# A change to a kernel

A Trainium2 kernel in raw Bass. Each change is traced through the code before it is run; then its result is given, and at the end why.

## The inputs

From the reference program:

~~~python
kernel_name = 'mk_prb_d1_jaxref_r8_32df17'
~~~

The reference program's inputs, by name, type and shape:

~~~text
L0_attn_x: float32 [8, 1024, 128]
L0_attn_W_off: float32 [128, 64]
L0_attn_b_off: float32 [64]
L0_attn_W_attn: float32 [128, 32]
L0_attn_b_attn: float32 [32]
L0_attn_W_out: float32 [128, 128]
L0_attn_b_out: float32 [128]
L0_ffn_router_w: float32 [8, 128]
L0_ffn_expert_bias: float32 [8]
L0_ffn_w1: float32 [8, 256, 128]
L0_ffn_w3: float32 [8, 256, 128]
L0_ffn_w2: float32 [8, 128, 256]
L0_ffn_sw1: float32 [2, 256, 128]
L0_ffn_sw3: float32 [2, 256, 128]
L0_ffn_sw2: float32 [2, 128, 256]
~~~

## The kernel

This version passes the check below. Parts that the changes do not touch are left out, as marked.

~~~python
from contextlib import ExitStack
import numpy as np
import concourse.bass as bass
from concourse import mybir
ALU = mybir.AluOpType
ACT = mybir.ActivationFunctionType
AX = mybir.AxisListType
F32 = mybir.dt.float32
F16 = mybir.dt.float16
I32 = mybir.dt.int32
I16 = mybir.dt.int16
U32 = mybir.dt.uint32
P = 128
BATCH, SEQ = 8, 1024
TOK = BATCH * SEQ
NT = TOK // P
BLK = 512
TPB = BLK // P
NB = TOK // BLK
TPS = SEQ // P
HEADS, POINTS = 8, 4
HP = HEADS * POINTS
E, NSH, HID = 8, 2, 256
NE = E + NSH
CHOICES = 2
PROJ = 2 * HP + E
NQ = 4
RING = 4
STEPS = -(-((CHOICES * TOK + E * (P - 1)) // P) // (2 * RING)) * RING
SLOTS = STEPS * 2 * P
ROWW = 130
CW, DEST = 128, 129
XS = 4096.0
WS = 64.0
EPS = 1e-5
LO16, HI16 = 16, 8
GRP = 8
NG = HP // GRP
W1, W3, W2 = 0, HID, 2 * HID
WCOL = 3 * HID
UNITS = TOK // BLK * NSH * 2
ROUND = 8
ROOT_STEP = 6
ATT = 4
APAIRS = NT // 2
EARLY_ROWS = 3
LOW_END = ROUND * ATT + 4
LAST_LOW = UNITS - 3
GAP_UNIT, SEG_UNIT, TAB_UNIT, TABLE_UNIT, LOGIT_UNIT, SIZE_UNIT, SCATTER_UNIT = 3, 5, 9, 11, 11, 13, 7
def constants():
# ... lines 51 to 59 left out
    return {
# ... lines 61 to 66 left out
        "from_last": wide(E - np.arange(E)).astype(f32),
        "tile": (p[:, None] + P * np.arange(2)[None, :]).astype(f32),
        "dest": np.stack([token, token + TOK], axis=1).astype(np.int32),
        "pad_row": pad,
        "ones32": np.ones((P, P), f32),
    }
def past(t, k):
    return not isinstance(t, int) or t >= k
def pipeline(eng, total, unroll, peel, parts, begin=lambda g: None):
    last = max(lag for lag, _ in parts)
    for s in range(unroll * peel):
        if s % unroll == 0:
            begin(s // unroll)
        for lag, part in parts:
            if s >= lag:
                part((s - lag) // unroll, (s - lag) % unroll)
    if peel < total // unroll:
        with eng.Fori(peel, total // unroll) as g:
            begin(g)
            for r in range(unroll):
                for lag, part in parts:
                    part(g + (r - lag) // unroll, (r - lag) % unroll)
    for s in range(total, total + last):
        if s % unroll == 0:
            begin(s // unroll)
        for lag, part in parts:
            if s - lag < total:
                part((s - lag) // unroll, (s - lag) % unroll)
def low_by_vector(n):
    return SCATTER_UNIT <= n < LOW_END or n >= LAST_LOW
def straight(lo, hi, parts):
    for s in range(lo, hi):
        for lag, part, first, last in parts:
            if first <= s - lag < last:
                part((s - lag) // ROUND, (s - lag) % ROUND)
def rounds(eng, lo, hi, parts):
    with eng.Fori(lo, hi) as g:
        for u in range(ROUND):
            for lag, part, _, _ in parts:
                part(g + (u - lag) // ROUND, (u - lag) % ROUND)
def layer_kernel(nc, x, wall, wproj, bproj, w_out, b_out, const, out, sorted_rows, y_rows):
    with ExitStack() as ctx:
        def sb(name, shape, dt):
            return ctx.enter_context(nc.sbuf_tensor(name, shape, dt))
        def sem(name):
            return ctx.enter_context(nc.semaphore(name))
        pAB = ctx.enter_context(nc.psum_tensor("pAB", [P, 4, 512], F32))
        pA, pB = pAB[:, 0:2, :], pAB[:, 2:4, :]
        pY = ctx.enter_context(nc.psum_tensor("pY", [P, 2, 512], F32))
        pV = ctx.enter_context(nc.psum_tensor("pV", [P, 2, 512], F32))
# ... lines 117 to 130 left out
        units = sb("units", [P, 4, 512], F32)
        silu, hf = units[:, 0:2, :], units[:, 2:4, :]
        xs = units[:].rearrange("p r (j c) -> p r j c", j=TPB)
        h_hi = sb("h_hi", [P, 4, 512], F16)
        h_lo = sb("h_lo", [P, 4, 512], F16)
        c = {}
        hotT = sb("hotT", [P, 2, 8 * P], F16)
        for name, a in const.items():
            c[name] = sb("c_" + name, list(a.shape), a.dtype)
        hot = sb("hot", [P, 2, TPS, NG, LO16, GRP], F16)
        hot_row = hot[:].rearrange("p s t g b h -> p (s t g b h)")
        early = hot_row.bitcast(F32)
        stats = early[:, 0:6 * NT].rearrange("p (t k) -> p t k", k=6)
        st = early[:, 6 * NT:14 * NT].rearrange("p (k t) -> p k t", t=NT)
        rt = early[:, 14 * NT:26 * NT].rearrange("p (k t) -> p k t", t=NT)
        free_hi = whi[:, NSH:, :].rearrange("p e c -> p (e c)").bitcast(F32)
        free_lo = wlo[:, NSH:, :].rearrange("p e c -> p (e c)").bitcast(F32)
        r8 = free_hi[:, 0:6 * NT * E].rearrange("p (k t e) -> p k t e", k=6, t=NT)
        scratch_a = free_lo[:, 0:NT * HP]
        scratch_b = free_hi[:, 0:NT * HP]
        member = free_lo[:, NT * HP:].bitcast(F16)[:, 0:E * NT]
        scan, place = (scratch_a[:, k * E * NT:(k + 1) * E * NT].rearrange("p (e t) -> p e t", e=E) for k in range(2))
        seg = sb("seg", [P, 8, E], F32)
        seg16 = sb("seg16", [P, E], F16)
        segi = sb("segi", [P, 2, E], I32)
        cw = sb("cw", [P, CHOICES, NT], F32)
        slot = sb("slot", [P, CHOICES, NT], I32)
        tab16 = sb("tab16", [P, 2], F16)
        tab_scr = sb("tab_scr", [P, 2, E], F32)
        tab_f = sb("tab_f", [P, 2], F32)
        experts = sb("experts", [1, 2 * P], I32)
        aw = sb("aw", [P, 2, TPB, NG, HI16, GRP], F32)
        aw_row = aw[:].rearrange("p s t g b h -> p (s t g b h)")
        wmax = aw_row[:, 0:2 * NT * HEADS].rearrange("p (k t h) -> p k t h", k=2, h=HEADS)
        fl16 = [free_hi[:, NT * HP:].bitcast(F16), hot_row[:, 0:NT * HP]]
        idx = free_lo[:, NT * HP:].bitcast(I16)
        size = scratch_b.rearrange("p (t k) -> p t k", k=HP)
        whole = scratch_a.bitcast(I32).rearrange("p (t k) -> p t k", k=HP)
        offsets = proj[:, :, 0:HP]
        weight = proj[:, :, HP:2 * HP]
        proj_i16 = proj[:].bitcast(I16)
        ilo, ihi = proj_i16[:, :, 0:HP], proj_i16[:, :, HP:2 * HP]
        table = sb("table", [P, BATCH, 2, HI16 * GRP], F16)
        attn = sb("attn", [P, 2, 8], F32)
        attn_all = sb("attn_all", [P, NT], F32)
        xr = (wraw[:].rearrange("p r c -> p (r c)")[:, 0:RING * 2 * ROWW].bitcast(I32)
              .rearrange("p (r k w) -> p r k w", r=RING, k=2))
        meta = sb("meta", [P, RING, 2, 2], I32)
        xrT = xT[:, 0:2].rearrange("p i s c -> p (i s c)").rearrange("p (r k s c) -> p r k s c", r=RING, k=2, s=2)
        yt = aw_row[:, 0:RING * 2 * P].rearrange("p (r k c) -> p r k c", r=RING, k=2)
        small = sb("small", [P, RING, P], F32)
        vscr = small[:].rearrange("p (t r) c -> p t (r c)", t=2)
        tsel = small[:].rearrange("p r c -> p (r c)").bitcast(F16).rearrange("p (g c) -> p g c", g=BATCH * 2)
        yidx = sb("yidx", [P, RING, 2], I32)
        y_all = [rows[:, :, 0:P].bitcast(F32),
                 xT[:].rearrange("p i s c -> p (i s c)").bitcast(F32).rearrange("p (t c) -> p t c", c=P)]
        rows16 = rows[:].bitcast(F16)
        rows32 = rows[:].bitcast(F32)
        xr16 = xr.bitcast(F16)
        meta32 = meta[:].bitcast(F32)
        pY16, pV16 = pY[:].bitcast(F16), pV[:].bitcast(F16)
        pT16 = pV16[:, 0, 0:4 * P].rearrange("p (k s c) -> p k s c", k=2, s=2)
        pS = pV[:, 1, :].rearrange("p (k s c) -> p k s c", k=2, s=2)
        x_in = [sem(f"x_in{q}") for q in range(NQ)]
        w_in = [sem("w_in0"), sem("w_in1")]
        const_in = sem("const_in")
        pad_out = sem("pad_out")
        w_split_hi = sem("w_split_hi")
        w_split = sem("w_split")
        wp_hi = sem("wp_hi")
        small_split = sem("small_split")
        pool_go = sem("pool_go")
        bo_zero = sem("bo_zero")
        stats_done = sem("stats_done")
        dv = sem("dv")
        var_ready = sem("var_ready")
        root_ready = sem("root_ready")
        xs_ready = sem("xs_ready")
        rows_hi = sem("rows_hi")
        rows_lo = sem("rows_lo")
        turned = sem("turned")
        xt_ready = sem("xt_ready")
        proj_done = sem("proj_done")
        proj_read = sem("proj_read")
        meta_init = sem("meta_init")
        scratch_free = sem("scratch_free")
        gap_ready = sem("gap_ready")
        choice_ready = sem("choice_ready")
        gap_exp = sem("gap_exp")
        cw_ready = sem("cw_ready")
        seg_ready = sem("seg_ready")
        seg_done = sem("seg_done")
        slot_ready = sem("slot_ready")
        tab_ready = sem("tab_ready")
        tab_done = sem("tab_done")
        experts_ready = sem("experts_ready")
        logit_ready = sem("logit_ready")
        clipped = sem("clipped")
        size_ready = sem("size_ready")
        logit_exp = sem("logit_exp")
        tsel_ready = sem("tsel_ready")
        table_done = sem("table_done")
        table_ready = sem("table_ready")
        csum_done = sem("csum_done")
        sorted_in = sem("sorted_in")
        l1 = sem("l1")
        silu_done = sem("silu_done")
        hf_done = sem("hf_done")
        hi_done = sem("hi_done")
        lo_done = sem("lo_done")
        lo_early = sem("lo_early")
        l2 = sem("l2")
        y_read = sem("y_read")
        hot_ready = sem("hot_ready")
        aw_ready = sem("aw_ready")
        hot_turned = sem("hot_turned")
        hotT_ready = sem("hotT_ready")
        v_done = sem("v_done")
        v_read = sem("v_read")
        attn_saved = sem("attn_saved")
        attn_added = sem("attn_added")
        d_in = [sem(f"d_in{r}") for r in range(RING)]
        d_turn = sem("d_turn")
        d_meta = sem("d_meta")
        d_xt = sem("d_xt")
        d_l1 = sem("d_l1")
        d_silu = sem("d_silu")
        d_hf = sem("d_hf")
        d_hi = sem("d_hi")
        d_lo = sem("d_lo")
        d_hturn = sem("d_hturn")
        d_hT = sem("d_hT")
        d_l2 = sem("d_l2")
        d_y = sem("d_y")
        d_out = [sem(f"d_out{r}") for r in range(RING)]
        y_in = [sem(f"y_in{r}") for r in range(4)]
        half_sum = sem("half_sum")
        fin = sem("fin")
        out_done = sem("out_done")
        n_const = len(const) + 4
        x_blk = x.rearrange("b (k p j) c -> (b k) p (j c)", p=P, j=TPB)
        out_blk = out.rearrange("b (k p j) c -> (b k) p (j c)", p=P, j=TPB)
        base_blk = base[:].rearrange("p (i j) c -> p i (j c)", j=TPB)
        sorted_steps = sorted_rows.rearrange("(s k p) w -> s p k w", k=2, p=P)
        y_blk = y_rows.rearrange("(k i p j) c -> k i p j c", k=CHOICES, p=P, j=TPB)
        def wait_low(eng, n, early=False):
            if isinstance(n, int) and n < SCATTER_UNIT:
                eng.wait_ge(lo_done, n + 1)
            elif isinstance(n, int) and n >= LAST_LOW:
                eng.wait_ge(lo_early, n + 1 - LAST_LOW + LOW_END - SCATTER_UNIT)
            elif low_by_vector(n) if isinstance(n, int) else early:
                eng.wait_ge(lo_early, n + (1 - SCATTER_UNIT))
            else:
                eng.wait_ge(lo_done, n + (1 - (LOW_END - SCATTER_UNIT)))
        block = ctx.enter_context(nc.Block())
        @block.sync
        def _(sp):
            for q in range(NQ):
                if q == NQ // 2:
                    sp.wait_ge(const_in, 16 * n_const)
                sp.dma_start(base_blk[:, NB // NQ * q:NB // NQ * (q + 1), :],
                             x_blk[NB // NQ * q:NB // NQ * (q + 1)].rearrange("i p w -> p i w")).then_inc(x_in[q], 16)
            sp.wait_ge(const_in, 16 * n_const)
            sp.dma_start(sorted_rows.rearrange("(t p) w -> p t w", p=P),
                         c["pad_row"][:].unsqueeze(1).broadcast_to([P, 2 * STEPS, ROWW])).then_inc(pad_out, 16)
            with sp.Fori(1, NE // 2) as g:
                for r in range(2):
                    sp.wait_ge(w_split, 2 * g + r - 1)
                    sp.dma_start(wraw[:, r, :], wall[bass.ds(2 * g + r, 1)].rearrange("o p w -> p (o w)")
                                 ).then_inc(w_in[r], 16)
            sp.wait_ge(w_split, NE)
            sp.wait_ge(sorted_in, 16 * CHOICES * NT)
            for r in range(RING):
                sp.dma_start(xr[:, r], sorted_steps[r]).then_inc(d_in[r], 16)
            with sp.Fori(1, STEPS // RING) as g:
                for r in range(RING):
                    sp.wait_ge(d_turn, RING * g + (r + 1 - RING))
                    sp.wait_ge(d_meta, RING * g + (r + 1 - RING))
                    sp.dma_start(xr[:, r], sorted_steps[bass.ds(RING * g + r, 1)].rearrange("o p k w -> p (o k) w")
                                 ).then_inc(d_in[r], 16)
            for r in range(RING):
                sp.wait_ge(d_out[r], 2 * 16 * (STEPS // RING))
            for r in range(4):
                for k in range(CHOICES):
                    sp.dma_start(y_all[k][:, TPB * r:TPB * r + TPB, :], y_blk[k, r]).then_inc(y_in[r], 16)
            with sp.Fori(1, NB // 4) as q:
                for r in range(4):
                    sp.wait_ge(y_in[r], 16 * CHOICES * q)
                    for k in range(CHOICES):
                        sp.dma_start(y_all[k][:, bass.ds(16 * q + 4 * r, TPB), :],
                                     y_blk[k, bass.ds(4 * q + r, 1)].rearrange("o p j c -> p (o j) c")
                                     ).then_inc(y_in[r], 16)
        @block.tensor
        def _(pe):
            pe.wait_ge(const_in, 16 * n_const)
            pe.matmul(pY[:, 1, 0:P], c["ones32"][:], wo[:], start=True, stop=True).then_inc(csum_done, 1)
            def turn(g, r):
                i = 4 * g + r
                pe.wait_ge(rows_lo, i + 1)
                if past(i, 2):
                    pe.wait_ge(xt_ready, i - 1)
                for bank, off in ((pA, 0), (pB, P)):
                    for j in range(TPB):
                        mm = pe.matmul(bank[:, r % 2, j * P:(j + 1) * P],
                                       rows16[:, bass.ds(TPB * i + j, 1), off:off + P].rearrange("p o c -> p (o c)"),
                                       c["ident"][:], start=True, stop=True)
                mm.then_inc(turned, 1)
            def project(g, r):
                i = 4 * g + r
                pe.wait_ge(xt_ready, i + 1)
                if past(i, 2):
                    pe.wait_ge(proj_read, i - 1)
                for j in range(TPB):
                    for m, (s, w) in enumerate(((0, 0), (0, 1), (1, 0), (1, 1))):
                        mm = pe.matmul(pV[:, r % 2, j * PROJ:(j + 1) * PROJ],
                                       xT[:, bass.ds(i, 1), s, j * P:(j + 1) * P].rearrange("p o c -> p (o c)"),
                                       wp[:, w, :], start=(m == 0), stop=(m == 3))
                mm.then_inc(proj_done, 1)
            pe.wait_ge(small_split, 1)
            pipeline(pe, NB, 4, 4, [(0, turn), (1, project)])
            def routing_products(g, u):
                n = ROUND * g + u
# ... lines 353 to 368 left out
            def first_products(b, u):
                n, x, h = 8 * b + u, (u // 2) % 2, u % 2
                if past(n, 2):
                    pe.wait_ge(hf_done, n - 1)
                xi = lambda s: xT[:, bass.ds(2 * b + u // 4, 1), s, :].rearrange("p o c -> p (o c)")
                for bank, col in ((pA, W1), (pB, W3)):
                    w = slice(col + h * P, col + (h + 1) * P)
                    pe.matmul(bank[:, u % 2, :], whi[:, x, w], xi(0), start=True, stop=False)
                    pe.matmul(bank[:, u % 2, :], whi[:, x, w], xi(1), start=False, stop=False)
                    mm = pe.matmul(bank[:, u % 2, :], wlo[:, x, w], xi(0), start=False, stop=True)
                mm.then_inc(l1, 1)
# ... lines 380 to 394 left out
            def turn_hot(g, u):
                m = ROUND * (g - ATT) + u
                if u % 4 == 0:
                    pe.wait_ge(hot_ready, 2 * (g - ATT) + (u // 4 + 1))
                if past(m, 1):
                    pe.wait_ge(hotT_ready, m)
                for k in range(2 * NG):
                    mm = pe.transpose(pV16[:, 0, k * P:(k + 1) * P],
                                      hot[:, u // 4, 2 * (u % 4) + k // NG, k % NG].rearrange("p b h -> p (b h)"),
                                      c["ident"][:])
                mm.then_inc(hot_turned, 1)
            def pick(g, u):
                m = ROUND * (g - ATT) + u
                pe.wait_ge(hotT_ready, m + 1)
                if past(m, 1):
                    pe.wait_ge(v_read, m)
                for k in range(2 * NG):
                    for s in range(2):
                        mm = pe.matmul(pV[:, 1, k * 64:(k + 1) * 64], hotT[:, u % 2, k * P:(k + 1) * P],
                                       table[:, bass.ds(2 * (g - ATT) + u // 4, 1), s, :].rearrange("p o c -> p (o c)"),
                                       start=(s == 0), stop=(s == 1))
                mm.then_inc(v_done, 1)
            pe.wait_ge(w_split, NSH)
            pe.wait_ge(small_split, 2)
            shared = [(0, first_products, 0, UNITS), (3, second_products, 0, UNITS)]
            routing = shared[:1] + [(0, routing_products, 0, UNITS)] + shared[1:]
            both = shared[:1] + [(0, turn_hot, ROUND * ATT, UNITS), (1, pick, ROUND * ATT, UNITS)] + shared[1:]
            straight(0, 2 * ROUND, routing)
            rounds(pe, 2, ATT, shared[:1] + [(3, lambda g, u: second_products(g, u, early=True), 0, UNITS)])
            pe.wait_ge(table_ready, 1)
            straight(ROUND * ATT, ROUND * (ATT + 1), both)
            rounds(pe, ATT + 1, UNITS // ROUND, both)
            straight(UNITS, UNITS + 3, both)
            pe.wait_ge(hotT_ready, APAIRS)
            now = []
            def load_experts(g):
                first = RING * g - 6
                lo = first if past(first, 0) else 0
                n = 8 - (lo - first if isinstance(g, int) else 0)
                _, values = nc.values_load_multi_w_load_instructions(
                    experts[0:1, bass.ds(2 * lo, 2 * n)],
                    engines=(mybir.EngineType.PE,), min_val=NSH, max_val=NE - 1,
                    skip_runtime_bounds_check_because="the table counts 1 to E experts that start at or before a tile")
                now[:] = [None] * (8 - n) + [values[2 * i:2 * i + 2] for i in range(n)]
            def r_turn(g, r):
                pe.wait_ge(d_in[r], 16 * (g + 1))
                if isinstance(g, int) and RING * g + r >= 1:
                    pe.wait_ge(d_xt, RING * g + r)
                for k in range(2):
                    for s in range(2):
                        mm = pe.transpose(pT16[:, k, s, :], xr16[:, r, k, s * P:(s + 1) * P], c["ident"][:])
                mm.then_inc(d_turn, 1)
            def r_first(g, r):
                t = RING * g + r
                if isinstance(g, int):
                    pe.wait_ge(d_xt, t + 1)
                    pe.wait_ge(hf_done, UNITS)
                    if t >= 2:
                        pe.wait_ge(d_hf, t - 1)
# ... lines 454 to 460 left out
            def r_hturn(g, r):
                t = RING * g + r
                pe.wait_ge(d_lo, t + 1)
                if past(t, 1):
                    pe.wait_ge(d_hT, t)
                else:
                    pe.wait_ge(y_read, NB)
                for s, part in enumerate((h_hi, h_lo)):
                    for k in range(4):
                        mm = pe.transpose(pY16[:, s, k * P:(k + 1) * P],
                                          part[:, r % 2, k * P:(k + 1) * P], c["ident"][:])
                mm.then_inc(d_hturn, 1)
            def r_second(g, r):
# ... lines 474 to 490 left out
                mm.then_inc(d_l2, 1)
            pipeline(pe, STEPS, RING, 2, [(6, r_second), (2, r_first), (4, r_hturn), (0, r_turn)], begin=load_experts)
        @block.scalar
        def _(act):
# ... lines 495 to 502 left out
            def split_high(g, r):
                act.wait_ge(w_in[r], 16 * (g + 1))
                nc.scalar.activation(whi[:, bass.ds(2 * g + r, 1), :].rearrange("p o c -> p (o c)"),
                                     wraw[:, r, :], ACT.Copy, scale=WS).then_inc(w_split_hi, 1)
            nc.scalar.activation(bo[0:1, 0, :], bo_raw[:], ACT.Copy, scale=WS).then_inc(wp_hi, 1)
            def root(half):
                part = slice(NT // 2 * half, NT // 2 * (half + 1))
                act.wait_ge(var_ready, half + 1)
                nc.scalar.activation(st[:, 5, part], st[:, 4, part], ACT.Sqrt).then_inc(root_ready, 1)
            root(0)
            def rows_high(g, r):
                i = 4 * g + r
                act.wait_ge(xs_ready, i + 1)
                nc.scalar.copy(rows16[:, bass.ds(TPB * i, TPB), 0:P], xs[:, r, :, :]).then_inc(rows_hi, 1)
            def turned_copy(g, r):
                i = 4 * g + r
                act.wait_ge(turned, i + 1)
                for s, bank in enumerate((pA, pB)):
                    a = nc.scalar.copy(xT[:, bass.ds(i, 1), s, :].rearrange("p o c -> p (o c)"), bank[:, r % 2, :])
                a.then_inc(xt_ready, 1)
            def second_root(g, r):
                if 4 * g + r == ROOT_STEP:
                    root(1)
            def shared_high(g, r):
                if g == 1 and r < NSH:
                    split_high(0, r)
            pipeline(act, NB, 4, 4, [(0, rows_high), (0, second_root), (0, shared_high), (2, turned_copy)])
            def exponentials(g, u):
                n = ROUND * g + u
# ... lines 532 to 542 left out
            def silu_unit(b, u):
                n = 8 * b + u
                act.wait_ge(l1, n + 1)
                if past(n, 2):
                    act.wait_ge(hf_done, n - 1)
                nc.scalar.activation(silu[:, u % 2, :], pA[:, u % 2, :], ACT.Silu,
                                     scale=1 / (XS * WS)).then_inc(silu_done, 1)
            def hi_unit(b, u):
                n = 8 * b + u
                act.wait_ge(hf_done, n + 1)
                if past(n, 4):
                    act.wait_ge(l2, n - 3)
                nc.scalar.copy(h_hi[:, u % 4, :], hf[:, u % 2, :]).then_inc(hi_done, 1)
            def hot_copy(g, u):
                m = ROUND * (g - ATT) + u
                act.wait_ge(hot_turned, m + 1)
                if past(m, 2):
                    act.wait_ge(v_done, m - 1)
                nc.scalar.copy(hotT[:, u % 2, :], pV16[:, 0, :]).then_inc(hotT_ready, 1)
            def routed_high(g, u):
                if u % 4 == 1:
                    split_high(g - (ATT - 1), u // 4)
            shared = [(0, silu_unit, 0, UNITS), (1, hi_unit, 0, UNITS)]
            routing = shared[:1] + [(0, exponentials, 0, UNITS)] + shared[1:]
            both = shared[:1] + [(0, hot_copy, ROUND * ATT, UNITS)] + shared[1:] + [(0, routed_high, ROUND * ATT, UNITS)]
            straight(0, 2 * ROUND, routing)
            rounds(act, 2, ATT, shared)
            act.wait_ge(scratch_free, 1)
            straight(ROUND * ATT, ROUND * (ATT + 1), both)
            rounds(act, ATT + 1, UNITS // ROUND, both)
            straight(UNITS, UNITS + 3, both)
            def r_xt(g, r):
                t = RING * g + r
                act.wait_ge(d_turn, t + 1)
                nc.scalar.copy(xrT[:, r], pT16).then_inc(d_xt, 1)
            def r_silu(g, r):
                t = RING * g + r
                act.wait_ge(d_l1, t + 1)
                if not past(t, 2):
                    act.wait_ge(hf_done, UNITS)
                    act.wait_ge(l2, UNITS)
                nc.scalar.activation(silu[:, r % 2, :].rearrange("p (k c) -> p k c", k=2),
                                     pAB[:, 2 * (r % 2):2 * (r % 2) + 2, 0:HID], ACT.Silu,
                                     scale=1 / (XS * WS)).then_inc(d_silu, 1)
            def r_hi(g, r):
                t = RING * g + r
                act.wait_ge(d_hf, t + 1)
                nc.scalar.copy(h_hi[:, r % 2, :], hf[:, r % 2, :]).then_inc(d_hi, 1)
            def r_hT(g, r):
                t = RING * g + r
                act.wait_ge(d_hturn, t + 1)
                if isinstance(g, int) and t >= 2:
                    act.wait_ge(d_l2, t - 1)
                nc.scalar.copy(h_hi[:, 2 + r % 2, :], pY16[:, 0, 0:512])
                nc.scalar.copy(h_lo[:, 2 + r % 2, :], pY16[:, 1, 0:512]).then_inc(d_hT, 1)
            pipeline(act, STEPS, RING, 2, [(3, r_silu), (1, r_xt), (5, r_hT), (3, r_hi)])
            with act.Fori(0, NB) as i:
                act.wait_ge(fin, i + 1)
# ... lines 601 to 604 left out
        def _(pool):
# ... lines 606 to 610 left out
            def rows_low(g, r):
                i = 4 * g + r
                pool.wait_ge(rows_hi, i + 1)
                pool.sem_inc(pool_go, 1)
                nc.gpsimd.tensor_tensor(rows16[:, bass.ds(TPB * i, TPB), P:2 * P], xs[:, r, :, :],
                                        rows16[:, bass.ds(TPB * i, TPB), 0:P], ALU.subtract).then_inc(rows_lo, 1)
            pipeline(pool, NB, 4, 1, [(0, rows_low)])
            early_rows = EARLY_ROWS * (ROUND * ATT - SCATTER_UNIT)
            def rows_due(n):
                if n < ROUND * ATT:
                    return max(0, n + 1 - SCATTER_UNIT) * EARLY_ROWS
                return early_rows + (n + 1 - ROUND * ATT) * (CHOICES * NT - early_rows) // (UNITS - ROUND * ATT)
            for n in range(UNITS):
                if n == SCATTER_UNIT:
                    pool.wait_ge(slot_ready, 1)
                    pool.wait_ge(cw_ready, 1)
# ... lines 627 to 641 left out
            def r_scatter(g, r):
                pool.wait_ge(d_y, RING * g + r + 1)
                pool.sem_inc(pool_go, 1)
                for k in range(2):
                    pool.indirect_dma_start(y_rows, bass.IndirectOffsetOnAxis(ap=yidx[:, r, k:k + 1].bitcast(U32), axis=0),
                                            yt[:, r, k, :], None, bounds_check=CHOICES * TOK - 1, oob_is_err=False
                                            ).then_inc(d_out[r], 16)
            pipeline(pool, STEPS, RING, 2, [(6, r_scatter)])
        @block.vector
        def _(dve):
            v = nc.vector
            steps = [0]
            def then(ins):
                steps[0] += 1
                ins.then_inc(dv, 1)
                dve.wait_ge(dv, steps[0])
            def split_low(g, r):
                row = lambda a: a[:, bass.ds(2 * g + r, 1), :].rearrange("p o c -> p (o c)")
                dve.wait_ge(w_split_hi, 2 * g + r + 1)
                v.scalar_tensor_tensor(row(wlo), wraw[:, r, :], WS, row(whi), ALU.mult, ALU.subtract).then_inc(w_split, 1)
            def block_statistics(i):
                if i % (NB // NQ) == 0:
                    dve.wait_ge(x_in[i // (NB // NQ)], 16)
                for t in range(TPB * i, TPB * (i + 1)):
                    ins = v.bn_stats(stats[:, t, :], base[:, t, :])
                ins.then_inc(stats_done, 1)
            def variances(half):
                part = slice(NT // 2 * half, NT // 2 * (half + 1))
                dve.wait_ge(stats_done, NB // 2 * (half + 1))
                of = lambda k: stats[:, part, k]
                v.tensor_tensor(st[:, 0, part], of(1), of(4), ALU.add)
                v.tensor_tensor(st[:, 2, part], of(2), of(5), ALU.add)
                then(v.tensor_tensor(st[:, 1, part], of(1), of(4), ALU.subtract))
                then(v.scalar_tensor_tensor(st[:, 3, part], st[:, 1, part], P / 4.0, st[:, 1, part], ALU.mult, ALU.mult))
                then(v.tensor_tensor(st[:, 2, part], st[:, 2, part], st[:, 3, part], ALU.add))
                v.tensor_scalar(st[:, 4, part], st[:, 2, part], 1.0 / P, EPS, ALU.mult, ALU.add).then_inc(var_ready, 1)
                then(v.tensor_scalar(st[:, 0, part], st[:, 0, part], 0.5, None, ALU.mult))
            def scales(half):
                row = lambda k: st[:, k, NT // 2 * half:NT // 2 * (half + 1)]
                dve.wait_ge(root_ready, half + 1)
                then(v.reciprocal(row(6), row(5)))
                then(v.tensor_tensor(row(6), row(6), row(4), ALU.mult))
                then(v.tensor_tensor(row(6), row(6), row(5), ALU.add))
                then(v.reciprocal(row(7), row(6)))
                then(v.tensor_scalar(row(7), row(7), 2 * XS, None, ALU.mult))
            for i in range(NB // 2):
                block_statistics(i)
            variances(0)
            dve.wait_ge(csum_done, 1)
            then(v.tensor_scalar(csum[:], pY[:, 1, 0:P], 1 / XS, None, ALU.mult))
            dve.wait_ge(wp_hi, 1)
            v.scalar_tensor_tensor(wp[:, 1, :], wp_raw[:], WS, wp[:, 0, :], ALU.mult, ALU.subtract).then_inc(small_split, 1)
            dve.wait_ge(wp_hi, 2)
            v.scalar_tensor_tensor(bo[0:1, 1, :], bo_raw[:], WS, bo[0:1, 0, :], ALU.mult, ALU.subtract).then_inc(small_split, 1)
            scales(0)
            def second_half(g, r):
                i = 4 * g + r
                for later in {0: (8, 9), 1: (10, 11), 2: (12,), 3: (13,), 4: (14,), 5: (15,)}.get(i, ()):
                    block_statistics(later)
                if i == ROOT_STEP - 1:
                    variances(1)
                if i == ROOT_STEP + 1:
                    scales(1)
            def normalise(g, r):
                i = 4 * g + r
                if past(i, 4):
                    dve.wait_ge(rows_lo, i - 3)
                for j in range(TPB):
                    t = TPB * i + j
                    ins = v.tensor_scalar(xs[:, r, j, :], base[:, bass.ds(t, 1), :].rearrange("p o c -> p (o c)"),
                                          st[:, 0, bass.ds(t, 1)], st[:, 7, bass.ds(t, 1)], ALU.subtract, ALU.mult)
                ins.then_inc(xs_ready, 1)
            def read_projections(g, r):
                i = 4 * g + r
                dve.wait_ge(proj_done, i + 1)
                v.scalar_tensor_tensor(proj[:, bass.ds(TPB * i, TPB), :],
                                       pV[:, r % 2, 0:TPB * PROJ].rearrange("p (j c) -> p j c", c=PROJ), 1 / (XS * WS),
                                       bp[:].unsqueeze(1).broadcast_to([P, TPB, PROJ]),
                                       ALU.mult, ALU.add).then_inc(proj_read, 1)
            def shared_low(g, r):
                if g == 1 and r >= 4 - NSH:
                    split_low(0, r - (4 - NSH))
            pipeline(dve, NB, 4, 4, [(0, normalise), (0, second_half), (0, shared_low), (4, read_projections)])
            def hf_unit(b, u):
                n = 8 * b + u
                dve.wait_ge(silu_done, n + 1)
                if past(n, 2):
                    wait_low(dve, n - 2)
                v.scalar_tensor_tensor(hf[:, u % 2, :], pB[:, u % 2, :], 1 / (XS * WS), silu[:, u % 2, :],
                                       ALU.mult, ALU.mult).then_inc(hf_done, 1)
            def add_shared(b, u):
                if u % 4 != 3:
                    return
                i = 2 * b + u // 4
                dve.wait_ge(l2, 4 * i + 4)
                row = base_blk[:, bass.ds(i, 1), :].rearrange("p o w -> p (o w)")
                v.scalar_tensor_tensor(row, pY[:, u // 4, :], 1 / WS, row, ALU.mult, ALU.add).then_inc(y_read, 1)
            def early_low(b, u):
                n = 8 * b + u
                dve.wait_ge(hi_done, n + 1)
                v.tensor_tensor(h_lo[:, u % 4, :], hf[:, u % 2, :], h_hi[:, u % 4, :],
                                ALU.subtract).then_inc(lo_early, 1)
            shared_parts = [(0, hf_unit, 0, UNITS), (1, early_low, SCATTER_UNIT, LOW_END), (4, add_shared, 0, UNITS)]
            unit = [0]
            def shared_unit():
                straight(unit[0], unit[0] + 1, shared_parts)
                unit[0] += 1
            dve.wait_ge(proj_read, NB)
            logits = proj[:, :, 2 * HP:PROJ]
            wide8 = lambda a: a.unsqueeze(2).broadcast_to([P, NT, E])
            from_last = c["from_last"][:].unsqueeze(1).broadcast_to([P, NT, E])
            def largest(values, eq, score, out_max, out_rank):
                then(v.tensor_reduce(out_max, values, AX.X, ALU.max))
                then(v.tensor_tensor(eq, values, wide8(out_max), ALU.is_equal))
                then(v.tensor_tensor(score, eq, from_last, ALU.mult))
                then(v.tensor_reduce(out_rank, score, AX.X, ALU.max))
            largest(logits, r8[:, 0], r8[:, 1], rt[:, 0, :], rt[:, 1, :])
            shared_unit()
            then(v.tensor_tensor(r8[:, 2], r8[:, 1], wide8(rt[:, 1, :]), ALU.is_equal))
            then(v.scalar_tensor_tensor(r8[:, 3], r8[:, 2], -1e30, logits, ALU.mult, ALU.add))
            shared_unit()
            largest(r8[:, 3], r8[:, 0], r8[:, 1], rt[:, 2, :], rt[:, 3, :])
            v.tensor_tensor(rt[:, 4, :], rt[:, 2, :], rt[:, 0, :], ALU.subtract).then_inc(gap_ready, 1)
            shared_unit()
            v.tensor_tensor(r8[:, 4], r8[:, 1], wide8(rt[:, 3, :]), ALU.is_equal).then_inc(choice_ready, 1)
            by_expert = lambda a: a.rearrange("p t e -> p e t")
            dve.wait_ge(choice_ready, 1)
            then(v.tensor_tensor(member.rearrange("p (e t) -> p e t", e=E), by_expert(r8[:, 2]), by_expert(r8[:, 4]),
                                 ALU.add))
            then(v.tensor_tensor_scan(scan.rearrange("p e t -> p (e t)"), member, member, 0.0, ALU.add, ALU.max))
            then(v.memset(seg[:, 0, :], 0.0))
            then(v.tensor_copy(seg[:, 0, 1:E], scan[:, 0:E - 1, NT - 1]))
            v.tensor_tensor(seg16[:], scan[:, :, NT - 1], seg[:, 0, :], ALU.subtract).then_inc(seg_ready, 1)
            shared_unit()
            dve.wait_ge(gap_exp, 1)
            then(v.tensor_scalar(rt[:, 6, :], rt[:, 5, :], 1.0, None, ALU.add))
            then(v.reciprocal(rt[:, 7, :], rt[:, 6, :]))
            then(v.tensor_scalar(cw[:, 0, :], rt[:, 7, :], 1 / (XS * WS), None, ALU.mult))
            dve.wait_ge(meta_init, 2)
            then(v.tensor_copy(rows32[:, :, CW], cw[:, 0, :]))
            v.tensor_tensor(cw[:, 1, :], cw[:, 0, :], rt[:, 5, :], ALU.mult).then_inc(cw_ready, 1)
            shared_unit()
            assert unit[0] >= SEG_UNIT
            dve.wait_ge(seg_done, 1)
            then(v.tensor_scalar(segi[:, 0, :], pV[:, 0, 32:32 + E], P - 1.0, None, ALU.add))
            then(v.tensor_scalar(segi[:, 1, :], segi[:, 0, :], 7, None, ALU.logical_shift_right))
            then(v.tensor_copy(seg[:, 1, :], segi[:, 1, :]))
            then(v.tensor_tensor_scan(seg[:, 2, :], seg[:, 1, :], seg[:, 1, :], 0.0, ALU.add, ALU.max))
            then(v.tensor_tensor(seg[:, 3, :], seg[:, 2, :], seg[:, 1, :], ALU.subtract))
            then(v.scalar_tensor_tensor(seg[:, 4, :], seg[:, 3, :], float(P), pV[:, 0, 0:E], ALU.mult, ALU.add))
            then(v.scalar_tensor_tensor(seg[:, 5, :], seg[:, 4, :], -1.0, seg[:, 0, :], ALU.add, ALU.subtract))
            then(v.tensor_tensor(place, scan, seg[:, 5, :].unsqueeze(2).broadcast_to([P, E, NT]), ALU.add))
            shared_unit()
            for k, choice in enumerate((r8[:, 2], r8[:, 4])):
                then(v.tensor_tensor(r8[:, 5], choice, place.rearrange("p e t -> p t e"), ALU.mult))
                then(v.tensor_reduce(rt[:, 10 + k, :], r8[:, 5], AX.X, ALU.add))
            v.tensor_copy(slot[:], rt[:, 10:12, :]).then_inc(slot_ready, 1)
            shared_unit()
            for k in range(2):
                then(v.tensor_scalar(tab_scr[:, k, :], seg[:, 3, :], c["tile"][:, k:k + 1], None, ALU.is_le))
            then(v.tensor_reduce(tab_f[:], tab_scr[:], AX.X, ALU.add))
            v.tensor_copy(tab16[:], tab_f[:]).then_inc(tab_ready, 1)
            first_row = xT[:, 0:NB:2, :, 0].unsqueeze(3).broadcast_to([P, BATCH, 2, HI16 * GRP])
            mask = c["high_mask"][:].unsqueeze(1).unsqueeze(1).broadcast_to([P, BATCH, 2, HI16 * GRP])
            dve.wait_ge(xt_ready, NB)
            then(v.tensor_tensor(tsel.rearrange("p (b s) c -> p b s c", s=2), mask, first_row, ALU.mult))
            shared_unit()
            weight4 = weight.rearrange("p t (h k) -> p t h k", k=POINTS)
            wide4 = lambda a: a.unsqueeze(3).broadcast_to([P, NT, HEADS, POINTS])
            then(v.tensor_reduce(wmax[:, 0], weight4, AX.X, ALU.max))
            shared_unit()
            assert unit[0] >= TAB_UNIT
            dve.wait_ge(tab_done, 1)
            then(v.tensor_scalar(experts[:], pV[0:1, 0, P:3 * P], float(NSH - 1), None, ALU.add))
            v.memset(seg[:, 0, 1:2], 0.0).then_inc(tsel_ready, 1)
            v.tensor_tensor(weight4, weight4, wide4(wmax[:, 0]), ALU.subtract).then_inc(logit_ready, 1)
            shared_unit()
            fl = [a.rearrange("p (t k) -> p t k", k=HP) for a in fl16]
            idx3 = idx.rearrange("p (t k) -> p t k", k=HP)
            v.tensor_scalar(offsets, offsets, 127.5, -128.0, ALU.min, ALU.max).then_inc(clipped, 1)
            shared_unit()
            assert unit[0] >= TABLE_UNIT
            dve.wait_ge(table_done, 1)
            same = c["same_gather"][:].unsqueeze(1).broadcast_to([P, 8, HI16 * GRP])
            for k in range(2):
                ins = v.tensor_tensor(table[:, 4 * k:4 * k + 4].rearrange("p b s c -> p (b s) c"),
                                      pV[:, k, :].rearrange("p (g c) -> p g c", g=8), same, ALU.mult)
            ins.then_inc(table_ready, 1)
            shared_unit()
            assert unit[0] >= LOGIT_UNIT
            dve.wait_ge(logit_exp, 1)
            then(v.tensor_reduce(wmax[:, 1], weight4, AX.X, ALU.add))
            shared_unit()
            then(v.reciprocal(wmax[:, 0], wmax[:, 1]))
            shared_unit()
            then(v.tensor_tensor(weight4, weight4, wide4(wmax[:, 0]), ALU.mult))
            shared_unit()
            assert unit[0] >= SIZE_UNIT
# ... lines 840 to 847 left out
            shared_unit()
            then(v.tensor_tensor(idx3, fl[1], fl[0], ALU.add))
            shared_unit()
            then(v.tensor_scalar(ilo, idx3, LO16 - 1, None, ALU.bitwise_and))
            then(v.tensor_scalar(ihi, idx3, 4, HI16 - 1, ALU.logical_shift_right, ALU.bitwise_and))
            v.memset(seg[:, 0, 0:1], 0.0).then_inc(scratch_free, 1)
            shared_unit()
            def one_hot(g, u):
                batch = 2 * (g - ATT) + (u // 4 + 1)
                if u % 4 == 0 and past(batch, 2):
                    dve.wait_ge(hot_turned, 4 * batch - 4)
                src = proj_i16[:, bass.ds(TPS * batch, TPS), 0:HP].rearrange("p t (g h) -> p t g h", h=GRP)
                for k in range(LO16 // 4 * (u % 4), LO16 // 4 * (u % 4 + 1)):
                    ins = v.tensor_scalar(hot[:, (u // 4 + 1) % 2, :, :, k, :], src, float(k), None, ALU.is_equal)
                if u % 4 == 3:
                    ins.then_inc(hot_ready, 1)
            def weighted_high(g, u):
                half = (ROUND // 2) * (g - ATT) + (u // 2 + 1)
                if u % 2 == 0 and past(half, 2):
                    dve.wait_ge(v_read, 2 * half - 2)
                tiles = bass.ds(TPB * half, TPB)
                src = proj_i16[:, tiles, HP:2 * HP].rearrange("p t (g h) -> p t g h", h=GRP)
                w = proj[:, tiles, HP:2 * HP].rearrange("p t (g h) -> p t g h", h=GRP)
                for k in range(HI16 // 2 * (u % 2), HI16 // 2 * (u % 2 + 1)):
                    ins = v.scalar_tensor_tensor(aw[:, (u // 2 + 1) % 2, :, :, k, :], src, float(k), w,
                                                 ALU.is_equal, ALU.mult)
                if u % 2 == 1:
                    ins.then_inc(aw_ready, 1)
            def weigh(g, u):
                m = ROUND * (g - ATT) + u
                if u % 4 == 0 and past(m, 8):
                    dve.wait_ge(attn_saved, 2 * (g - ATT) + (u // 4 - 1))
                if u % 2 == 0:
                    dve.wait_ge(aw_ready, (ROUND // 2) * (g - ATT) + (u // 2 + 1))
                dve.wait_ge(v_done, m + 1)
                for t in range(2):
                    ins = v.tensor_tensor_reduce(vscr[:, t, :], pV[:, 1, t * 256:(t + 1) * 256],
                                                 aw[:, (u // 2) % 2, 2 * (u % 2) + t].rearrange("p g a h -> p (g a h)"),
                                                 1.0, 0.0, ALU.mult, ALU.add,
                                                 attn[:, u // 4, 2 * (u % 4) + t:2 * (u % 4) + t + 1])
                ins.then_inc(v_read, 1)
            def keep_sums(g, u):
                if u % 4 == 3:
                    m = ROUND * (g - ATT) + u
                    dve.wait_ge(v_read, m + 1)
                    v.tensor_copy(attn_all[:, bass.ds(ROUND * (2 * (g - ATT) + u // 4), 8)],
                                  attn[:, u // 4, :]).then_inc(attn_saved, 1)
            def routed_low(g, u):
                if u % 4 == 2:
                    split_low(g - (ATT - 1), u // 4)
            while unit[0] < ROUND * ATT - 8:
                shared_unit()
            assert unit[0] == ROUND * ATT - 8
            for n in range(8):
                shared_unit()
                one_hot(ATT - 1 + (n + 4) // ROUND, (n + 4) % ROUND)
                if n >= 4:
                    weighted_high(ATT - 1 + (n + 2) // ROUND, (n + 2) % ROUND)
            start, end = ROUND * ATT, UNITS
            both = shared_parts[:2] + [(1, early_low, LAST_LOW, UNITS), (0, one_hot, start + 4, end - 4), (1, weigh, start, end),
                                       (0, weighted_high, start + 2, end - 2), (1, keep_sums, start, end),
                                       (0, routed_low, start, end)] + shared_parts[2:]
            straight(start, start + ROUND, both)
            rounds(dve, ATT + 1, UNITS // ROUND - 1, both[:1] + both[3:])
            straight(UNITS - ROUND, UNITS + 4, both)
            wait_low(dve, UNITS - 1)
            def r_meta(g, r):
                dve.wait_ge(d_in[r], 16 * (g + 1))
                if past(RING * g + r, RING):
                    dve.wait_ge(d_y, RING * g + r - RING + 1)
                v.tensor_copy(meta[:, r], xr[:, r, :, CW:CW + 2]).then_inc(d_meta, 1)
            def r_hf(g, r):
                t = RING * g + r
                dve.wait_ge(d_meta, t + 1)
                dve.wait_ge(d_silu, t + 1)
                for k in range(2):
                    ins = v.scalar_tensor_tensor(hf[:, r % 2, k * HID:(k + 1) * HID],
                                                 pAB[:, 2 * (r % 2) + k, HID:2 * HID], meta32[:, r, k, 0:1],
                                                 silu[:, r % 2, k * HID:(k + 1) * HID], ALU.mult, ALU.mult)
                ins.then_inc(d_hf, 1)
            def r_lo(g, r):
                t = RING * g + r
                dve.wait_ge(d_hi, t + 1)
                v.tensor_tensor(h_lo[:, r % 2, :], hf[:, r % 2, :], h_hi[:, r % 2, :], ALU.subtract).then_inc(d_lo, 1)
            def r_y(g, r):
                t = RING * g + r
                dve.wait_ge(d_l2, t + 1)
                if past(t, RING):
                    dve.wait_ge(d_out[r], 2 * 16 * g)
                v.tensor_reduce(yt[:, r], pS.rearrange("p k s c -> p k c s"), AX.X, ALU.add)
                v.tensor_copy(yidx[:, r, :], meta[:, r, :, 1]).then_inc(d_y, 1)
            def add_attention(tile):
                row = base[:, bass.ds(tile, 1), :].rearrange("p o c -> p (o c)")
                return v.scalar_tensor_tensor(row, csum[:], attn_all[:, bass.ds(tile, 1)], row, ALU.mult, ALU.add)
            peel = 2
            for_each = STEPS // RING - peel
            adds = NT // for_each
            def r_attention(g, r):
                if not isinstance(g, int):
                    for tile in range(adds * r // RING, adds * (r + 1) // RING):
                        add_attention(adds * (g - peel) + tile)
            dve.wait_ge(y_read, NB)
            dve.wait_ge(attn_saved, BATCH)
            pipeline(dve, STEPS, RING, peel, [(4, r_lo), (3, r_hf), (6, r_y), (2, r_meta), (0, r_attention)])
            for tile in range(adds * for_each, NT):
                ins = add_attention(tile)
            ins.then_inc(attn_added, 1)
            dve.wait_ge(attn_added, 1)
            dve.wait_ge(y_read, NB)
            with dve.Fori(0, NB // 4) as q:
                for r in range(4):
                    dve.wait_ge(y_in[r], 16 * CHOICES * (q + 1))
                    tiles = base[:, bass.ds(4 * (4 * q + r), TPB), :]
                    for k in range(CHOICES):
                        if k:
                            dve.wait_ge(half_sum, 4 * q + (r + 1))
                        ins = v.scalar_tensor_tensor(tiles, y_all[k][:, bass.ds(4 * (4 * q + r), TPB), :], 1 / WS, tiles,
                                                     ALU.mult, ALU.add).then_inc(fin if k else half_sum, 1)
def kernel(**inputs):
    import concourse.bacc as _bacc
    from concourse.bass_utils import run_bass_kernel_spmd as _run
    a = {k.replace("L0_attn_", "").replace("L0_ffn_", "f_"): np.asarray(v) for k, v in inputs.items()}
    wproj = np.concatenate([a["W_off"][:, 0::2], a["W_attn"], a["f_router_w"].T], axis=1)
    bproj = np.concatenate([a["b_off"][0::2], a["b_attn"], a["f_expert_bias"]])
    w1 = np.concatenate([a["f_sw1"], a["f_w1"]])
    w3 = np.concatenate([a["f_sw3"], a["f_w3"]])
    w2 = np.concatenate([a["f_sw2"], a["f_w2"]])
    by_half = w2.transpose(0, 2, 1).reshape(NE, HID // P, P, P).transpose(0, 2, 1, 3).reshape(NE, P, HID)
    wall = np.concatenate([w1.transpose(0, 2, 1), w3.transpose(0, 2, 1), by_half], axis=2)
    const = constants()
    arrays = {
        "x": a["x"], "wall": wall, "wproj": wproj, "bproj": np.broadcast_to(bproj[None, :], (P, PROJ)),
        "w_out": a["W_out"], "b_out": a["b_out"][None, :],
    }
    arrays = {k: np.ascontiguousarray(v) for k, v in arrays.items()}
    arrays |= {"c_" + k: np.ascontiguousarray(v) for k, v in const.items()}
    nc = _bacc.Bacc("TRN2", target_bir_lowering=False, num_devices=1)
    dram = {k: nc.dram_tensor("in_" + k, v.shape, mybir.dt.from_np(v.dtype), kind="ExternalInput").ap()
            for k, v in arrays.items()}
    out = nc.dram_tensor("out_dram", a["x"].shape, F32, kind="ExternalOutput").ap()
    sorted_rows = nc.dram_tensor("sorted_rows", [SLOTS, ROWW], I32, kind="Internal").ap()
    y_rows = nc.dram_tensor("y_rows", [CHOICES * TOK, P], F32, kind="Internal").ap()
    consts = {k: dram["c_" + k] for k in const}
    layer_kernel(nc, dram["x"], dram["wall"], dram["wproj"], dram["bproj"], dram["w_out"], dram["b_out"],
                 consts, out, sorted_rows, y_rows)
    got = _run(nc, [{"in_" + k: v for k, v in arrays.items()}], core_ids=[0])
    return got.results[0]["out_dram"]
~~~

## The check

Each version is built for the chip and then run in the instruction-level simulator with its race detector on. The run must end, and the outputs must be finite and agree with the reference within bounds. A version can fail by a data race, a semaphore race, a deadlock, NaN or inf, wrong values, a read of memory that it has not written, or a refusal by the build. The simulator fills memory that was never written with NaN and refuses most reads of bytes that still belong to an earlier tile.

## Change 1, to the kernel above

~~~diff
--- before.py
+++ after.py
@@ -741,7 +741,7 @@
                 dve.wait_ge(hi_done, n + 1)
                 v.tensor_tensor(h_lo[:, u % 4, :], hf[:, u % 2, :], h_hi[:, u % 4, :],
                                 ALU.subtract).then_inc(lo_early, 1)
-            shared_parts = [(0, hf_unit, 0, UNITS), (1, early_low, SCATTER_UNIT, LOW_END), (4, add_shared, 0, UNITS)]
+            shared_parts = [(1, early_low, SCATTER_UNIT, LOW_END), (0, hf_unit, 0, UNITS), (4, add_shared, 0, UNITS)]
             unit = [0]
             def shared_unit():
                 straight(unit[0], unit[0] + 1, shared_parts)
~~~

### Trace

1. The diff has one hunk. It swaps the first two entries of `shared_parts`, so `early_low` becomes entry 0 and `hf_unit` entry 1. `early_low` touches `hf`, `h_hi`, `h_lo`, `hi_done` and `lo_early`. `hf_unit` touches `pB`, `silu`, `hf`, `silu_done`, `hf_done` and, through `wait_low`, `lo_done` or `lo_early`. The list is also sliced by position in `both`.

2. Constants: UNITS = 8192/512·2·2 = 64, LOW_END = 8·4+4 = 36, LAST_LOW = 61 and SCATTER_UNIT = 7. `low_by_vector` therefore holds for units 7 to 35 and 61 to 63.

3. Can the swap alone stall the vector queue in the unrolled steps? At step 7 no `early_low` runs, because 7-1 = 6 lies below 7. At step 8 `early_low(7)` waits `hi_done` 8, which needs `hf_done` 8 from `hf_unit(7)`, issued at step 7. Then `hf_unit(8)` waits through `wait_low(dve, 6)` for `lo_done` 7. At step 9 `early_low(8)` precedes `hf_unit(9)`, which waits `lo_early` 1 for unit 7. All of these increments were issued earlier, so the swap closes here on `hf_done` of the previous step.

4. Does the swap hurt the `hf` slots? `hf_unit(n)` overwrites slot n%2, last read for unit n-2. `early_low(n-1)` reads the other slot. `wait_low(dve, n - 2)` still stands before the overwrite, so this closes.

5. Next come the slices. `both = shared_parts[:2] + [(1, early_low, LAST_LOW, UNITS), (0, one_hot, ...` gives entries 0 `early_low`, 1 `hf_unit`, 2 `early_low` for the tail, 3 `one_hot`, and so on. `straight(32, 40, both)` keeps the ranges: `hf_unit` runs for 32 to 39 and `early_low` for 31 to 35. Up to unit 39 the set of instructions is intact.

6. The loop is `rounds(dve, ATT + 1, UNITS // ROUND - 1, both[:1] + both[3:])`, that is g = 5 and 6, units 40 to 55. `both[:1]` was `hf_unit`; it is now `early_low`. `both[3:]` starts at `one_hot`, so `hf_unit` is absent from the loop. `rounds` unpacks `for lag, part, _, _ in parts`, so the range 7 to 35 does not hold `early_low` back.

7. First trip, g = 5, u = 0, lag 1: `part(5 + (-1)//8, 7)` is `early_low(4, 7)`, so n = 39. It waits `hi_done` 40. `hf_unit(39)` ran in the straight part, and `hi_unit(39)` on the scalar engine follows from `hf_done` 40, so the wait passes. The instruction then writes `h_lo[:, 3, :]`.

8. Who else writes that slot for unit 39? `wait_low` sends units 36 to 60 to `lo_done`: for 39 it asks n + (1 - 29) = 11, the seven units 0 to 6 plus units 36 to 39. The vector code increments only `lo_early`, so a different producer makes this low half. Its body and that of `second_products` are left out (lines 627 to 641 and 380 to 394), but `lo_done` is awaited for exactly that product, the unit's `h_lo` half.

9. Is the new write ordered with that producer? The vector queue's waits on `lo_done` sit in `hf_unit` through `wait_low`. The last one issued is `hf_unit(39)` waiting for unit 37, `lo_done` 9. The wait covering unit 39 would have come in `hf_unit(41)`, which has disappeared. In the other direction, the extra `lo_early` increment is not what unit 39's consumers wait for. The overview page of the Trainium skill says that engines run in parallel and synchronise only through semaphores. Two writes to `h_lo` slot 3 are unordered.

10. First trip still, u = 1: `early_low(40)` waits `hi_done` 41. That needs `hi_unit(40)`, which waits `hf_done` 41. Only `hf_unit(40)` raises it, and it is not issued. The vector queue stops there for ever, so the rest of this trip and the last trip are never reached. This is a certain hang, one unit after the race.

11. At u = 0 of this trip, `weigh(39)` waits `v_done` 8 and `add_shared(35)` is filtered by u%4 except at 3, where it waits `l2` 36. Both have producers already issued, so neither stops the queue before the fault.

12. Weighing: the forecast is failure. The unordered double write of `h_lo[:, 3, :]` for unit 39 comes first, since the vector instruction passes its wait and the other producer's unit 39 can also run, `hi_done` 40 being reached. The hang on `hi_done` 41 follows and is the strong alternative, should the detector not report the overlap first. The race detector is expected to stop the run with a data race.

Verdict before the run: it fails with a data race (chance of passing: 2 in 100).

### Result

The version failed with a data race.

~~~text
RaceCondition: Single-core race (core 0)
WRITE(h_lo) without proper synchronization with prior op WRITE(h_lo) which is DVE instruction #429, but this WRITE is only synchronized with DVE instructions through #419.
Prior Instruction I-5521 : DVE TensorTensor wait:S[hi_done]>=R[DVE_tmp_5518] out=[dt.float16@h_lo_set+1536:[[2048, 128], [1, 512]]] in=[dt.float32@units_set+1536:[[2048, 128], [1, 512]], dt.float16@h_hi_set+1536:[[2048, 128], [1, 512]]] op=AluOpType.subtract  update:S[lo_early]++1
Current Instruction I-4560 :  PL TensorTensor wait:S[hi_done]>=40 out=[dt.float16@h_lo_set+1536:[[2048, 128], [1, 512]]] in=[dt.float32@units_set+1536:[[2048, 128], [1, 512]], dt.float16@h_hi_set+1536:[[2048, 128], [1, 512]]] op=AluOpType.subtract  update:S[lo_done]++1
~~~

## Trying a fix

Steps 6 to 9 found this fault: `both[:1]` now selects `early_low`. DVE instruction #429 (I-5521) writes `h_lo_set+1536`, slot 3, while Pool I-4560 writes it for unit 39 at `hi_done` 40, synchronised with DVE only through #419. The loop slice must select `hf_unit`, now entry 1, keeping the swap.

~~~diff
--- before.py
+++ after.py
@@ -909,5 +909,5 @@
                                        (0, routed_low, start, end)] + shared_parts[2:]
             straight(start, start + ROUND, both)
-            rounds(dve, ATT + 1, UNITS // ROUND - 1, both[:1] + both[3:])
+            rounds(dve, ATT + 1, UNITS // ROUND - 1, both[1:2] + both[3:])
             straight(UNITS - ROUND, UNITS + 4, both)
             wait_low(dve, UNITS - 1)
~~~

The loop again runs `hf_unit` for units 40 to 55 and no `early_low`, so Pool alone writes those low halves and `hf_done` 41 is raised. The swap remains in the straight parts. There `early_low(n - 1)` needs `hi_done` n, hence `hf_done` n, and the printed scalar and tensor steps before it need nothing from `hf_unit(n)`. The left-out routing bodies could hide a cycle, but their vector producers are issued before the step. A pass is expected. Chance of passing: 95 in 100.

The patched version passed the check.

The pass confirms that the cause was right and that the one-line patch cures the fault. It adds no wait, gives up no part of the swap and bears out the forecast that no cycle was hidden; the patched version was not run on a chip. The loop holds no `early_low`, so the swap acts only in the straight parts. The tail entry `(1, early_low, LAST_LOW, UNITS)` still follows `hf_unit`, which is no fault.

## Why change 1 failed

The rule comes from the code: `rounds` unpacks `for lag, part, _, _ in parts` and drops the stored ranges, so the slice alone decides what the loop runs. Before the change, `hf_unit` at position 0 protected the loop.

A chip would be harmed, though both subtracts name the same inputs in the message, so the hang is the surer harm. The architecture page of the Trainium skill says engines run in parallel and synchronise only through semaphores. By the code, `early_low(40)` then waits for `hi_done` 41, which needs the missing `hf_unit(40)`, so the queue would hang (not run).

The trace in hindsight. The forecast was right. Steps 6 and 7 decided it. The result settles step 8's doubt about the other producer, which rested on left-out lines: it is Pool. The figures of steps 8 and 9 agree with the code: 11 for unit 39, and `hf_unit(39)` waits for unit 37, `lo_done` 9. One step is false: step 11 says "`add_shared(35)` is filtered by u%4 except at 3, where it waits `l2` 36". At u = 0, lag 4, `add_shared` gets (4, 4), unit 36, and returns at once; unit 35 ran in the straight part. The hang of step 10 was not run, since the race stopped the run first; the patched version issues `hf_unit(40)` and lacks it.

To carry over. When entries of a list are reordered, look for slices or indices of that list by position, and check whether the loop that takes the slice still applies the range stored in each entry.
